# Double-depth staging for the attention and layer table writes, with the writer waiting directly on DMA completion, and projection loops in pairs of batches

A Trainium2 kernel in raw Bass, reviewed for correctness before it was run.

## The reference

~~~python
import numpy as np
import jax
import jax.numpy as jnp
def _softmax(x, axis=-1):
    return jax.nn.softmax(x, axis=axis)
def _gelu(x):
    return jax.nn.gelu(x, approximate=True)
def _silu(x):
    return jax.nn.silu(x)
def _sigmoid(x):
    return jax.nn.sigmoid(x)
def _layernorm(x, axis=-1, eps=1e-05):
    m = jnp.mean(x, axis=axis, keepdims=True)
    v = jnp.var(x, axis=axis, keepdims=True)
    return (x - m) / jnp.sqrt(v + eps)
def _scatter_add(tgt, idx, src, axis=0):
    return tgt.at[idx].add(src)
def _segment_sum(src, seg, n):
    return jax.ops.segment_sum(src, seg, n)
kernel_name = 'mk_gnn_preln_d2_gnn_r8_291909'
def setup_inputs(seed: int=0):
    np.random.seed(seed)
    _w = jnp.asarray
    def _rec_inputs():
        import jax
        import jax.numpy as jnp
        _gk = jax.random.key(seed)
        x = -0.0003713 + 1 * jax.random.normal(jax.random.fold_in(_gk, 1), (6250, 256), jnp.float32)
        _s = jax.random.randint(jax.random.fold_in(_gk, 2), (50000,), 0, 6250, jnp.int32)
        _d = jax.random.randint(jax.random.fold_in(_gk, 3), (50000,), 0, 6250, jnp.int32)
        _loop = jnp.arange(6250, dtype=jnp.int32)
        src = jnp.concatenate([_s, _d, _loop])
        dst = jnp.concatenate([_d, _s, _loop])
        _o = jnp.argsort(dst, stable=True)
        src = src[_o]
        dst = dst[_o]
        return (x, src, dst)
    x, src, dst = _rec_inputs()
    def _L0_gnn_setup():
        import jax, jax.numpy as jnp
        import numpy as np
        N_NODES = 6250
        N_EDGES = 100000
        D_IN = 256
        D_OUT = 64
        N_HEADS = 4
        key = jax.random.key(seed)
        k1, k2, k3, k4 = jax.random.split(key, 4)
        x = jax.random.normal(k1, (N_NODES, D_IN), dtype=jnp.float32)
        W = jax.random.normal(k2, (N_HEADS, D_IN, D_OUT), dtype=jnp.float32) * np.sqrt(2.0 / (D_IN + D_OUT))
        a = jax.random.normal(k3, (N_HEADS, 2 * D_OUT), dtype=jnp.float32) * np.sqrt(2.0 / (2 * D_OUT + 1))
        edge_index = jax.random.randint(k4, (N_EDGES, 2), 0, N_NODES, dtype=jnp.int32)
        return {'x': x, 'W': W, 'a': a, 'edge_index': edge_index}
    _L0_gnn_all = _L0_gnn_setup()
    _L0_gnn_in = {k: v for k, v in _L0_gnn_all.items() if k in ('W', 'a')}
    del _L0_gnn_all
    def _L1_gnn_setup():
        import jax, jax.numpy as jnp
        import numpy as np
        N_NODES = 6250
        N_EDGES = 100000
        D = 256
        GD_STEPS = 5
        key = jax.random.key(seed)
        k1, k2, k3, k4 = jax.random.split(key, 4)
        x = jax.random.normal(k1, (N_NODES, D), dtype=jnp.float32)
        edge_index = jax.random.randint(k2, (2, N_EDGES), 0, N_NODES, dtype=jnp.int64)
        scale = 1.0 / np.sqrt(D)
        W0 = jax.random.normal(k3, (GD_STEPS, D, D), dtype=jnp.float32) * scale
        W1 = jax.random.normal(k4, (GD_STEPS, D, D), dtype=jnp.float32) * scale
        return {'x': x, 'edge_index': edge_index, 'W0': W0, 'W1': W1}
    _L1_gnn_all = _L1_gnn_setup()
    _L1_gnn_in = {k: v for k, v in _L1_gnn_all.items() if k in ('W0', 'W1')}
    del _L1_gnn_all
    return {'x': x, 'src': src, 'dst': dst, 'L0_gnn_W': _L0_gnn_in['W'], 'L0_gnn_a': _L0_gnn_in['a'], 'L1_gnn_W0': _L1_gnn_in['W0'], 'L1_gnn_W1': _L1_gnn_in['W1']}
def reference(x, src, dst, L0_gnn_W, L0_gnn_a, L1_gnn_W0, L1_gnn_W1):
    import jax
    import jax.numpy as jnp
    def _L0_gnn_ref(x, W, a, edge_index):
        import jax, jax.numpy as jnp
        import numpy as np
        N_NODES = 6250
        N_EDGES = 100000
        D_IN = 256
        D_OUT = 64
        N_HEADS = 4
        rows = edge_index[:, 0]
        cols = edge_index[:, 1]
        h = jnp.einsum('nd,hdo->hno', x, W)
        a1, a2 = (a[:, :D_OUT], a[:, D_OUT:])
        s1 = jnp.einsum('hno,ho->hn', h, a1)
        s2 = jnp.einsum('hno,ho->hn', h, a2)
        e = jax.nn.leaky_relu(s1[:, rows] + s2[:, cols], negative_slope=0.2)
        seg_max = jax.vmap(lambda v: jax.ops.segment_max(v, rows, num_segments=N_NODES))(e)
        ex = jnp.exp(e - seg_max[:, rows])
        seg_sum = jax.vmap(lambda v: jax.ops.segment_sum(v, rows, num_segments=N_NODES))(ex)
        alpha = ex / seg_sum[:, rows]
        msg = alpha[:, :, None] * h[:, cols]
        out = jax.vmap(lambda m: jax.ops.segment_sum(m, rows, num_segments=N_NODES))(msg)
        out = jax.nn.relu(out)
        return jnp.transpose(out, (1, 0, 2)).reshape(N_NODES, N_HEADS * D_OUT)
    def _L1_gnn_ref(x, edge_index, W0, W1):
        import jax, jax.numpy as jnp
        import numpy as np
        N_NODES = 6250
        N_EDGES = 100000
        D = 256
        GD_STEPS = 5
        n = x.shape[0]
        row, col = (edge_index[0], edge_index[1])
        deg = jax.ops.segment_sum(jnp.ones((edge_index.shape[1],), dtype=x.dtype), col, num_segments=n)
        dinv = jnp.where(deg > 0, jax.lax.rsqrt(jnp.where(deg > 0, deg, 1.0)), 0.0)
        norm = (dinv[row] * dinv[col])[:, None]
        steps = W0.shape[0]
        for k in range(steps):
            agg = jax.ops.segment_sum(x[row] * norm, col, num_segments=n)
            x = x @ W0[k].T + agg @ W1[k].T
        return x
    edge_index = jnp.stack([src, dst])
    edge_index_t = jnp.stack([src, dst], axis=1)
    h = jnp.maximum(_layernorm(x, axis=-1), 0.0)
    x = x + _L0_gnn_ref(h, L0_gnn_W, L0_gnn_a, edge_index_t)
    h = jnp.maximum(_layernorm(x, axis=-1), 0.0)
    x = x + _L1_gnn_ref(h, edge_index, L1_gnn_W0, L1_gnn_W1)
    return x
_drawn_inputs = setup_inputs
def setup_inputs(seed=0):
    import zlib
    import numpy as np
    out = dict(_drawn_inputs(seed))
    spreads = {}
    factors = {}
    for name, (base, spread) in spreads.items():
        noise = np.random.default_rng([zlib.crc32(name.encode()), seed]).standard_normal(out[name].shape)
        drawn = base * np.exp(spread * noise) if base else spread * noise
        out[name] = jnp.asarray(drawn.astype(out[name].dtype))
    for name, factor in factors.items():
        out[name] = (out[name] * factor).astype(out[name].dtype)
    return out
~~~

## The kernel before

This version passed the check below.

Parts that the change does not touch are left out, as marked.

~~~python
import concourse.bass as bass
from concourse import mybir
F32 = mybir.dt.float32
BF16 = mybir.dt.bfloat16
I32 = mybir.dt.int32
ALU = mybir.AluOpType
ACT = mybir.ActivationFunctionType
AX = mybir.AxisListType
P = 128
N, D = 6250, 256
HEADS, DH = 4, 64
E = 106250
LAYERS = 5
EPS = 1e-5
NT = -(-N // P)
LAST = N - (NT - 1) * P
ET = -(-E // P)
GROUP = 4
RING = 4
BODY = GROUP * RING
PER = 832
STEPS = PER
BODIES = STEPS // BODY
SC = -(-STEPS // P)
SPAD = SC * P
U = 7
NB = NT // U
HD = D + HEADS
PX = HD + HEADS
SU = 8
SGROUPS = PER // SU
FAR = 100000
NEG = -1e30
FULL, PART = (ET - 1) // P * P, (ET - 1) % P
REST = E - (ET - 1) * P
RUNS, RUNS_REST = E // PER, E % PER
BANKS = 4
CREDIT = BANKS
AHEAD = 2
W = 2 * P
DG = 4
def program(nc, x, src, dst, w_att, a_att, w0t, w1t, out):
    def sb(name, shape, dt=F32):
        return nc.alloc_sbuf_tensor(name, shape, dt)
    def dram(name, shape, dt=F32):
        return nc.dram_tensor(name, shape, dt, kind="Internal").ap()
    att_table = dram("att_table", (NT * P, D))
    s2_table = dram("s2_table", (NT * P, HEADS))
    runmax_table = dram("runmax_table", (P * PER, HEADS))
# ... lines 50 to 52 left out
    X = sb("X", [P, NT, D])
    RES = sb("RES", [P, NT * D])
    ACC = sb("ACC", [P, (NT + 1) * HD])
# ... lines 56 to 129 left out
    hot_hi = deg_hot[:, :, DG * P:dw].rearrange("p b (s m) -> p b s m", m=NT)
    acc_nodes = ACC[:].rearrange("p (n f) -> p n f", f=HD)
    acc_feats = ACC[:, 0:(NT + 1) * D].rearrange("p (c n m) -> p c n m", c=2, m=P)
    stats = ybuf[:].rearrange("p u f -> p (u f)")[:, 0:NT * 6].rearrange("p (n k) -> p n k", k=6)
    res3 = RES[:].rearrange("p (n f) -> p n f", f=D)
    sums_now = [rows[:, u, 0:D].rearrange("p (c m) -> p c m", c=2) for u in range(U)]
    psum = nc.alloc_psum_tensor("psum", [P, 2 * BANKS, 512], F32)
    agg, tps, dps = psum[:, 0:BANKS, :], psum[:, BANKS:BANKS + 2, :], psum[:, BANKS + 2:BANKS + 4, :]
    stage_ps = [agg[:, b, 0:D] for b in range(4)] + [tps[:, 0, 0:D], tps[:, 1, 0:D], dps[:, 1, 0:D]]
    S = nc.alloc_semaphore
    cleared, consts = S("cleared"), S("consts")
    edge_in, x_in, w_in, a_in, lay_in = S("edge_in"), S("x_in"), S("w_in"), S("a_in"), S("lay_in")
    dve_step, pool_step = S("dve_step"), S("pool_step")
    steps_f, stepsT, steps_copied = S("steps_f"), S("stepsT"), S("steps_copied")
    hot_ready, hot_counted = S("hot_ready"), S("hot_counted")
    plan_ready = S("plan_ready")
    wext_ready = S("wext_ready")
    var_ready, std_ready, norm_ready = S("var_ready"), S("std_ready"), S("norm_ready")
    h_ready, h_tr, hT_ready, proj_ready, proj_copied, att_sent, batch_out, table1 = (
        S("h_ready"), S("h_tr"), S("hT_ready"), S("proj_ready"), S("proj_copied"), S("att_sent"), S("batch_out"), S("table1"))
    s2idx_ready, s2_saved = S("s2idx_ready"), S("s2_saved")
    s2_landed = [S("s2_landed0"), S("s2_landed1")]
    fresh_ready = S("fresh_ready")
    onehot_ready, step_summed, step_added = S("onehot_ready"), S("step_summed"), S("step_added")
    idx_ready = S("idx_ready")
    rows_landed = [S(f"rows_landed{h}") for h in range(RING)]
    deg_ready, cum_ready, pos_ready = S("deg_ready"), S("cum_ready"), S("pos_ready")
    carry_ready, carryT, carry_done, carry_back = S("carry_ready"), S("carryT"), S("carry_done"), S("carry_back")
    runmax_ready, runmax_out, nbr_in, sc_ready = S("runmax_ready"), S("runmax_out"), S("nbr_in"), S("sc_ready")
    zeros_ready, zeros_out, values_out, run_in = S("zeros_ready"), S("zeros_out"), S("values_out"), S("run_in")
    p_ready, p_out, prow_in, prowT, pstep_ready, p_placed, weighted, weighted_last = (
        S("p_ready"), S("p_out"), S("prow_in"), S("prowT"), S("pstep_ready"), S("p_placed"), S("weighted"), S("weighted_last"))
    gap_ready = S("gap_ready")
    acc_free, acc_clear, res_ready = S("acc_free"), S("acc_clear"), S("res_ready")
    x0_ready, y_ready, y_sent, y_batch = S("x0_ready"), S("y_ready"), S("y_sent"), S("y_batch")
    table_ready = S("table_ready")
    w_layer = S("w_layer")
    z_copy, z_tr, z_copyT, z_ps, z_done = S("z_copy"), S("z_tr"), S("z_copyT"), S("z_ps"), S("z_done")
    passes_added = S("passes_added")
    g_copy, g_ps, g_x = S("g_copy"), S("g_ps"), S("g_x")
    out_ready, out_sent = S("out_ready"), S("out_sent")
    Q_ATT, Q_LAYER = 0, 1
    def step_tiles(engine, body):
        _, tiles = nc.values_load_multi_w_load_instructions(
            ntile[0:1, bass.ds(body * BODY, BODY)], engines=(engine,), min_val=0, max_val=NT - 1,
            skip_runtime_bounds_check_because="a node's tile, held under NT when the windows are made")
        return tiles
    with nc.Block() as block:
        @block.sync
        def _(sp):
            sp.nop(nofuse=True).then_inc(batch_out, 1)
            sp.nop(nofuse=True).then_inc(y_batch, 1)
            sp.wait_ge(cleared, 1)
            for v, chk in ((dst, dchk), (src, schk)):
                sp.dma_start(chk[:, 0:SC - 1, :], v[0:FULL * P].rearrange("(c p e) -> p c e", p=P, e=P)).then_inc(edge_in, 16)
                sp.dma_start(chk[0:PART, SC - 1, :], v[FULL * P:(FULL + PART) * P].rearrange("(p e) -> p e", e=P)).then_inc(edge_in, 16)
                sp.dma_start(chk[PART:PART + 1, SC - 1, 0:REST], v[(ET - 1) * P:E].rearrange("(p e) -> p e", p=1)).then_inc(edge_in, 16)
            sp.dma_start(X[:, 0:NT - 1, :], x[0:(NT - 1) * P, :].rearrange("(n p) f -> p n f", p=P)).then_inc(x_in, 16)
# ... lines 188 to 190 left out
            for v, lay in ((src, sidx), (dst, dcur)):
                sp.dma_start(lay[0:RUNS, 0:PER], v[0:RUNS * PER].rearrange("(p j) -> p j", j=PER)).then_inc(lay_in, 16)
                sp.dma_start(lay[RUNS:RUNS + 1, 0:RUNS_REST], v[RUNS * PER:E].rearrange("(p j) -> p j", p=1)).then_inc(lay_in, 16)
            sp.dma_start(dprev[0:1, 1:PER], dst[0:PER - 1].rearrange("(p j) -> p j", p=1)).then_inc(lay_in, 16)
            sp.dma_start(dprev[1:RUNS, :], dst[PER - 1:RUNS * PER - 1].rearrange("(p j) -> p j", j=PER)).then_inc(lay_in, 16)
            sp.dma_start(dprev[RUNS:RUNS + 1, 0:RUNS_REST + 1], dst[RUNS * PER - 1:E].rearrange("(p j) -> p j", p=1)).then_inc(lay_in, 16)
            with sp.Fori(0, NB) as i:
                for u in range(U):
                    sp.wait_ge(proj_copied, i * U + u + 1 + 2)
                    sp.dma_start(att_table[bass.ds((i * U + u) * P, P), :], ybuf[:, u, 0:D]).then_inc(att_sent, 16)
                    sp.dma_start(s2_table[bass.ds((i * U + u) * P, P), :], ybuf[:, u, D:HD]).then_inc(att_sent, 16)
                sp.wait_ge(att_sent, (i + 1) * (U * 32))
                sp.nop(nofuse=True).then_inc(batch_out, 1)
            sp.wait_ge(zeros_ready, 1)
            sp.dma_start(run_table[0:P * PER, :].rearrange("(p j) h -> p (j h)", p=P), accf[:, 0:PER * 2 * HEADS]).then_inc(zeros_out, 16)
            sp.wait_ge(runmax_ready, 1)
            sp.dma_start(runmax_table.rearrange("(p j) h -> p j h", p=P), runmax).then_inc(runmax_out, 16)
            sp.wait_ge(values_out, 16 * NT)
            sp.dma_start(run, run_table[0:P * PER, :].rearrange("(p j) h -> p j h", p=P)).then_inc(run_in, 16)
# ... lines 210 to 213 left out
                w = min(P, STEPS - c * P)
                sp.dma_start(prow[0:w, c, :, :].rearrange("p e h -> p (e h)"), p_table[c * P:c * P + w, :]).then_inc(prow_in, 16)
            sp.dma_start(wB[:], w1t[0:1].rearrange("l (c p) f -> p (l c) f", p=P)).then_inc(w_layer, 16)
            sp.wait_ge(proj_ready, NT + 2)
            sp.dma_start(wA[:, :, 0:D], w0t[0:1].rearrange("l (c p) f -> p (l c) f", p=P)).then_inc(w_layer, 16)
            def send_y(k):
                with sp.Fori(0, NB) as i:
                    for u in range(U):
                        sp.wait_ge(y_ready, k * NT + i * U + u + 1)
                        sp.dma_start(y_table[bass.ds((i * U + u) * P, P), :], ybuf[:, u, 0:D]).then_inc(y_sent, 16)
                    sp.wait_ge(y_sent, (k * NB + i + 1) * (U * 16))
                    sp.nop(nofuse=True).then_inc(y_batch, 1)
            send_y(0)
            with sp.Fori(1, LAYERS) as k:
                send_y(k)
                sp.wait_ge(g_ps, k * NT + U)
                sp.dma_start(wA[:, :, 0:D], w0t[bass.ds(k, 1)].rearrange("l (c p) f -> p (l c) f", p=P)).then_inc(w_layer, 16)
                sp.dma_start(wB[:], w1t[bass.ds(k, 1)].rearrange("l (c p) f -> p (l c) f", p=P)).then_inc(w_layer, 16)
            send_y(LAYERS)
            for c in range(U):
                sp.wait_ge(out_ready, c + 1)
                t0, t1 = c * NB, (c + 1) * NB
                if c < U - 1:
                    sp.dma_start(out[t0 * P:t1 * P, :].rearrange("(n p) f -> p n f", p=P), X[:, t0:t1, :]).then_inc(out_sent, 16)
                else:
                    sp.dma_start(out[t0 * P:(NT - 1) * P, :].rearrange("(n p) f -> p n f", p=P), X[:, t0:NT - 1, :]).then_inc(out_sent, 16)
                    sp.dma_start(out[(NT - 1) * P:N, :], X[0:LAST, NT - 1, :]).then_inc(out_sent, 16)
            sp.wait_ge(out_sent, 16 * (U + 1))
        @block.gpsimd
        def _(pool):
# ... lines 244 to 246 left out
            pool.memset(tri, 1.0).then_inc(pool_step, 1)
            pool.wait_ge(pool_step, 1)
            pool.affine_select(out=ident[:], in_=ident[:], compare_op=ALU.not_equal, fill=1.0, base=0,
                               pattern=[[-1, P]], channel_multiplier=1)
            pool.affine_select(out=tri, in_=tri, compare_op=ALU.is_ge, fill=0.0, base=0,
                               pattern=[[1, P]], channel_multiplier=-1).then_inc(consts, 1)
            pool.wait_ge(batch_out, NB + 1)
            with pool.Fori(0, SGROUPS // 2) as i:
                for h in range(2):
                    pool.wait_ge(s2idx_ready, 2 * i + h + 1)
                    pool.nop(nofuse=True)
                    for u in range(SU):
                        pool.indirect_dma_start(s2_rows[:, h, u, :], None, s2_table,
                                                bass.IndirectOffsetOnAxis(ap=s2_idx[:, h, u:u + 1], axis=0)).then_inc(s2_landed[h], 16)
            pool.wait_ge(runmax_out, 16)
            pool.wait_ge(pos_ready, 1)
            for n in range(NT):
                pool.indirect_dma_start(nbr_max[:, n, :], None, runmax_table,
                                        bass.IndirectOffsetOnAxis(ap=last_edge[:, n:n + 1], axis=0)).then_inc(nbr_in, 16)
            def gather(q, table, width):
                with pool.Fori(0, BODIES) as i:
                    for h in range(RING):
                        pool.wait_ge(idx_ready, (q * BODIES + i) * RING + h + 1)
                        pool.nop(nofuse=True)
                        for u in range(GROUP):
                            pool.indirect_dma_start(rows[:, h * GROUP + u, 0:width], None, table,
                                                    bass.IndirectOffsetOnAxis(ap=gidx_now[:, h, u:u + 1], axis=0)).then_inc(rows_landed[h], 16)
            pool.wait_ge(sc_ready, 1)
            pool.wait_ge(zeros_out, 16)
            for n in range(NT):
                pool.indirect_dma_start(run_table, bass.IndirectOffsetOnAxis(ap=first_edge[:, n:n + 1], axis=0),
                                        node_sc[:, n, :, :].rearrange("p t a -> p (t a)"), None).then_inc(values_out, 16)
            gather(0, att_table, D)
            pool.wait_ge(acc_free, 1)
            pool.memset(ACC[:], 0.0).then_inc(acc_clear, 1)
            with pool.Fori(1, LAYERS + 1) as k:
                pool.wait_ge(y_batch, k * NB + 1)
                pool.nop(nofuse=True)
                gather(k, y_table, D)
                for i in range(NB):
                    pool.wait_ge(g_copy, (k - 1) * NT + (i + 1) * U)
                    pool.nop(nofuse=True)
                    pool.memset(acc_feats[:, :, i * U:(i + 1) * U, :], 0.0).then_inc(acc_clear, 1)
        @block.scalar
        def _(act):
            act.nop(nofuse=True).then_inc(hT_ready, 2)
            act.wait_ge(var_ready, 1)
            act.activation(rstd[:], rstd[:], ACT.Sqrt).then_inc(std_ready, 1)
            act.wait_ge(norm_ready, 1)
            with act.Fori(0, NB) as i:
                def normalise(u):
                    n = i * U + u
                    act.wait_ge(h_tr, n + (2 if u == 0 else 1))
                    act.nop(nofuse=True)
                    act.activation(tileS[:, u % 2, :], X[:, bass.ds(n, 1), :], ACT.Relu, bias=shift[:, bass.ds(n, 1)],
                                   scale=rstd[:, bass.ds(n, 1)]).then_inc(h_ready, 1)
                normalise(0)
                for u in range(U):
                    n = i * U + u
                    if u + 1 < U:
                        normalise(u + 1)
                    act.wait_ge(h_tr, n + 3)
                    act.wait_ge(proj_ready, n + (2 if u == 0 else 1))
                    act.activation(tileT[:, u % 2, :, :], tps[:, u % 2, 0:D].rearrange("p (c m) -> p c m", c=2), ACT.Copy).then_inc(hT_ready, 1)
            act.wait_ge(lay_in, 112)
            for h in range(2):
                act.activation(s2_idx[:, h, :], sidx[:, h * SU:(h + 1) * SU], ACT.Copy).then_inc(s2idx_ready, 1)
            with act.Fori(0, SGROUPS // 2) as i:
                for h in range(2):
                    act.wait_ge(s2_landed[h], (i + 1) * (16 * SU))
                    act.nop(nofuse=True)
                    act.activation(s2e[:, bass.ds((2 * i + h) * SU, SU), :], s2_rows[:, h, :, :], ACT.Copy).then_inc(s2_saved, 1)
                    act.activation(s2_idx[:, h, :], sidx[:, bass.ds((2 * i + h + 2) * SU, SU)], ACT.Copy).then_inc(s2idx_ready, 1)
            act.wait_ge(plan_ready, 1)
            act.activation(dinv[:], cum[:, 2, :], ACT.Sqrt).then_inc(std_ready, 1)
            for h in range(RING):
                act.activation(gidx_now[:, h, :], gidx[:, h * GROUP:(h + 1) * GROUP], ACT.Copy).then_inc(idx_ready, 1)
            def next_index(q, i, h):
                act.wait_ge(step_summed, ((q * BODIES + i) * RING + h + 1) * GROUP + CREDIT)
                act.nop(nofuse=True)
                act.activation(gidx_now[:, h, :], gidx[:, bass.ds((i * RING + h + RING) * GROUP, GROUP)], ACT.Copy).then_inc(idx_ready, 1)
            act.wait_ge(gap_ready, 1)
            act.activation(s2e, s2e, ACT.Exp).then_inc(p_ready, 1)
# ... lines 330 to 334 left out
            def weight_rows(i, h):
                j = i * RING + h
                act.activation(rows[:, h * GROUP:(h + 1) * GROUP, D:HD], pstep[:, bass.ds(j * GROUP, GROUP), :], ACT.Copy).then_inc(p_placed, 1)
                act.wait_ge(rows_landed[h], (i + 1) * (16 * GROUP))
                act.nop(nofuse=True)
                for s in range(GROUP):
                    for hd in range(HEADS - 1):
                        r = rows[:, h * GROUP + s, hd * DH:(hd + 1) * DH]
                        last = act.activation(r, r, ACT.Copy, scale=pflat[:, bass.ds((j * GROUP + s) * HEADS + hd, 1)])
                last.then_inc(weighted, 1)
            def attention_body(i, more):
# ... lines 346 to 351 left out
            weight_rows(0, 0)
            with act.Fori(0, BODIES - 1) as i:
                attention_body(i, True)
            attention_body(BODIES - 1, False)
            act.wait_ge(var_ready, 2)
            act.activation(rstd[:], rstd[:], ACT.Sqrt).then_inc(std_ready, 1)
            act.wait_ge(norm_ready, 2)
            with act.Fori(0, NT) as n:
                act.activation(X[:, bass.ds(n, 1), :], res3[:, bass.ds(n, 1), :], ACT.Relu, bias=shift[:, bass.ds(n, 1)],
                               scale=rstd[:, bass.ds(n, 1)]).then_inc(x0_ready, 1)
            act.wait_ge(x0_ready, NT)
            with act.Fori(1, LAYERS + 1) as k:
                act.wait_ge(g_x, (k - 1) * NT + U)
                act.nop(nofuse=True)
                def body(i, dense):
                    for h in range(RING):
                        next_index(Q_LAYER - 1 + k, i, h)
                        m = k * NT - NT + i
                        if dense and h == 0:
                            act.activation(tileS[:, 0, :], X[:, bass.ds(i, 1), :], ACT.Copy).then_inc(z_copy, 1)
                        if dense and h == 1:
                            act.wait_ge(z_tr, m + 1)
                            act.activation(tileT[:, 0, :, :], tps[:, 0, 0:D].rearrange("p (c m) -> p c m", c=2), ACT.Copy).then_inc(z_copyT, 1)
                        if dense and h == 2:
                            act.wait_ge(z_ps, m + 1)
                            act.nop(nofuse=True)
                            act.activation(X[:, bass.ds(i, 1), :], dps[:, 0, 0:D], ACT.Copy).then_inc(z_done, 1)
                with act.Fori(0, NT) as i:
                    body(i, True)
                with act.Fori(NT, BODIES) as i:
                    body(i, False)
                act.wait_ge(passes_added, k)
                act.nop(nofuse=True)
                with act.Fori(0, NB) as i:
                    for u in range(U):
                        n = i * U + u
                        act.wait_ge(g_ps, (k - 1) * NT + n + 1)
                        act.nop(nofuse=True)
                        act.activation(sums_now[u], acc_feats[:, :, bass.ds(n, 1), :], ACT.Copy).then_inc(g_copy, 1)
        @block.vector
        def _(dve):
# ... lines 393 to 403 left out
            nc.vector.memset(ones[:], 1.0)
            nc.vector.memset(zeros_b[:], 0.0)
            nc.vector.memset(zero[:], 0.0)
            nc.vector.memset(node_sc[:], 0.0).then_inc(cleared, 1)
            dve.engine_nop().then_inc(proj_copied, 2)
            def layernorm(tiles):
                with dve.Fori(0, NT) as n:
                    nc.vector.bn_stats(stats[:, bass.ds(n, 1), :], tiles[:, bass.ds(n, 1), :])
                link(dve.engine_nop())
                mean, var = meanvar[:, :, 0], meanvar[:, :, 1]
                link(nc.vector.tensor_tensor(var, stats[:, :, 1], stats[:, :, 4], ALU.subtract))
                link(nc.vector.tensor_tensor(var, var, var, ALU.mult))
                link(nc.vector.tensor_scalar(var, var, 0.25, EPS, ALU.mult, ALU.add))
                link(nc.vector.tensor_tensor(mean, stats[:, :, 2], stats[:, :, 5], ALU.add))
                link(nc.vector.scalar_tensor_tensor(rstd[:], mean, 1.0 / D, var, ALU.mult, ALU.add))
                link(nc.vector.tensor_tensor(mean, stats[:, :, 1], stats[:, :, 4], ALU.add))
                nc.vector.tensor_scalar(mean, mean, 0.5, None, ALU.mult).then_inc(var_ready, 1)
            def layernorm_end(count):
                dve.wait_ge(std_ready, count)
                link(nc.vector.reciprocal(rstd[:], rstd[:]))
                link(nc.vector.tensor_tensor(shift[:], meanvar[:, :, 0], rstd[:], ALU.mult))
                nc.vector.tensor_scalar(shift[:], shift[:], -1.0, None, ALU.mult).then_inc(norm_ready, 1)
            dve.wait_ge(edge_in, 96)
            dve.wait_ge(consts, 1)
            link(nc.vector.tensor_single_scalar(first_i[:], dchk[:, :, 0], 7, ALU.arith_shift_right))
            link(nc.vector.tensor_copy(first_f[:, 0, :], first_i[:]))
            link(nc.vector.tensor_scalar(first_f[:, 0, :], first_f[:, 0, :], float(NT - 1), None, ALU.min))
            nc.vector.tensor_scalar(first_f[:, 1, :], first_f[:, 0, :], -float(P), None, ALU.mult)
            nc.vector.tensor_copy(srowf, schk)
# ... lines 433 to 449 left out
            for b in range(2):
                w = (min(SC, 4 * b + 4) - 4 * b) * P
                nc.vector.tensor_copy(loc[:, b * 512:b * 512 + w], agg[:, b, 0:w])
                nc.vector.tensor_copy(gidx[:, b * 512:b * 512 + w], agg[:, 2 + b, 0:w])
                nc.vector.tensor_copy(ntile[:, b * 512:b * 512 + w], dps[0:1, b, 0:w])
                w = min(w, STEPS - b * 512)
                last = nc.vector.tensor_copy(dst_i[:, b * 512:b * 512 + w], tps[:, b, 0:w])
# ... lines 457 to 462 left out
            nc.vector.tensor_copy(dst_lo, drowi[:, 0, :])
            link(nc.vector.tensor_copy(dst_hi, drowi[:, 1, :]))
            nc.vector.memset(accf[:, 0:PER * 2 * HEADS], 0.0).then_inc(zeros_ready, 1)
            dve.wait_ge(lay_in, 112)
            link(nc.vector.tensor_tensor(fresh, dcur, dprev, ALU.not_equal))
            link(nc.vector.tensor_scalar(fresh, fresh, NEG, None, ALU.mult))
            with dve.Fori(0, NB) as i:
                dve.wait_ge(batch_out, i + 1)
                dve.nop(nofuse=True)
                for u in range(U):
                    n = i * U + u
                    dve.wait_ge(proj_ready, n + 3)
                    nc.vector.tensor_copy(ybuf[:, u, :], dps[:, u % 2, 0:HD])
                    nc.vector.tensor_copy(node_sc[:, bass.ds(n, 1), 0, :], dps[:, u % 2, HD:PX]).then_inc(proj_copied, 1)
            with dve.Fori(0, STEPS // DG // 2) as i:
                for b in range(2):
                    dve.wait_ge(hot_counted, 2 * i + b + 1)
                    col = bass.ds((2 * i + b) * DG, DG)
                    nc.vector.tensor_tensor(hot_lo[:, b, :, :], iota_free[:, 0:P].unsqueeze(1).broadcast_to([P, DG, P]),
                                            dst_lo[:, col].unsqueeze(2).broadcast_to([P, DG, P]), ALU.is_equal)
                    nc.vector.tensor_tensor(hot_hi[:, b, :, :], iota_free[:, 0:NT].unsqueeze(1).broadcast_to([P, DG, NT]),
# ... lines 484 to 487 left out
            def make_onehot(slot, col):
                nc.vector.tensor_scalar(onehot[:, slot, :], iota_free[:], loc[:, col], None, ALU.is_equal).then_inc(onehot_ready, 1)
            def step(q, i, s, n, add):
                T = (q * BODIES + i) * BODY + s
                dve.wait_ge(step_summed, T + AHEAD + 1)
                make_onehot((s + AHEAD) % BANKS, bass.ds(i * BODY + s + AHEAD, 1))
                dve.wait_ge(step_summed, T + 1 + CREDIT)
                dve.wait_ge(step_added, T + CREDIT)
# ... lines 496 to 499 left out
            def add_attention(n, b):
                t = acc_nodes[:, bass.ds(n, 2), :]
                return nc.vector.tensor_tensor(t, t, psum[:, 2 * b:2 * b + 2, 0:HD], ALU.add)
            def sum_body(q, i, add, between=None):
                for s, n in enumerate(step_tiles(mybir.EngineType.DVE, i)):
                    step(q, i, s, n, add)
                    if between and s % GROUP == 0:
                        between(s // GROUP + 1)
            def weight_last(i, h):
                r = rows[:, h * GROUP:(h + 1) * GROUP, (HEADS - 1) * DH:D]
                dve.wait_ge(rows_landed[h], (i + 1) * (16 * GROUP))
                nc.vector.tensor_tensor(r, r, pstep[:, bass.ds((i * RING + h) * GROUP, GROUP), HEADS - 1:HEADS].broadcast_to([P, GROUP, DH]),
                                        ALU.mult).then_inc(weighted_last, 1)
            dve.engine_nop().then_inc(step_added, CREDIT)
            dve.wait_ge(cum_ready, 1)
# ... lines 515 to 523 left out
            link(nc.vector.tensor_tensor(first_edge[:], cum[:, 0, :], cum[:, 1, :], ALU.add))
            nc.vector.tensor_scalar(cum[:, 2, :], degree[:, 0:NT], 1.0, None, ALU.max).then_inc(plan_ready, 1)
            dve.wait_ge(std_ready, 2)
            link(nc.vector.reciprocal(dinv[:], dinv[:]))
# ... lines 528 to 550 left out
            link(nc.vector.tensor_tensor(nbr_max, nbr_max, node_sc[:, 0:NT, 0, :], ALU.add))
            nc.vector.scalar_tensor_tensor(node_sc[:, 0:NT, 1, :], nbr_max, 0.2, nbr_max, ALU.mult, ALU.max).then_inc(sc_ready, 1)
            dve.wait_ge(run_in, 16)
            for v in range(2 * HEADS):
# ... lines 555 to 562 left out
            nc.vector.tensor_tensor_scan(carry_row[:, 2, 1:P + 1], carry_row[:, 1, 0:P], carry_row[:, 0, 0:P],
                                         0.0, ALU.mult, ALU.add).then_inc(carry_done, 1)
            dve.wait_ge(carry_back, 2)
            link(nc.vector.tensor_copy(carry_in[:], dps[:, 0, 0:2 * HEADS]))
# ... lines 567 to 571 left out
            link(nc.vector.tensor_tensor(s2e, s2e, run[:, :, HEADS:2 * HEADS], ALU.subtract))
            nc.vector.tensor_scalar(s2e, s2e, 0.0, None, ALU.min).then_inc(gap_ready, 1)
            dve.wait_ge(gap_ready, 1)
            nc.vector.memset(ACC[:], 0.0).then_inc(acc_clear, 1)
# ... lines 576 to 579 left out
            weight_last(0, 0)
            with dve.Fori(0, BODIES - 1) as i:
                sum_body(Q_ATT, i, add_attention, lambda h: weight_last(i, h) if h < RING else weight_last(i + 1, 0))
            sum_body(Q_ATT, BODIES - 1, add_attention, lambda h: weight_last(BODIES - 1, h) if h < RING else None)
            dve.wait_ge(step_added, STEPS + CREDIT)
            link(nc.vector.tensor_scalar(rden, acc_nodes[:, 0:NT, D:HD], 1e-30, None, ALU.max))
            link(nc.vector.reciprocal(rden, rden))
            a4v = acc_nodes[:, 0:NT, 0:D].rearrange("p n (a o) -> p n a o", a=HEADS)
            link(nc.vector.tensor_tensor(a4v, a4v, rden.unsqueeze(3).broadcast_to([P, NT, HEADS, DH]), ALU.mult))
            nc.vector.scalar_tensor_tensor(res3, acc_nodes[:, 0:NT, 0:D], 0.0, X[:], ALU.max, ALU.add).then_inc(acc_free, 1)
            dve.wait_ge(acc_free, 1)
            layernorm(res3)
            layernorm_end(3)
            with dve.Fori(0, NB) as i:
                dve.wait_ge(y_batch, i + 1)
                dve.nop(nofuse=True)
                for u in range(U):
                    n = i * U + u
                    dve.wait_ge(x0_ready, n + 1)
                    nc.vector.tensor_scalar(ybuf[:, u, 0:D], X[:, bass.ds(n, 1), :], dinv[:, bass.ds(n, 1)], None, ALU.mult).then_inc(y_ready, 1)
            dve.engine_nop().then_inc(g_x, U)
            with dve.Fori(1, LAYERS + 1) as k:
                dve.wait_ge(acc_clear, (k - 1) * NB + 2)
                dve.nop(nofuse=True)
                with dve.Fori(0, BODIES) as i:
                    sum_body(Q_LAYER - 1 + k, i, add_layer)
                dve.wait_ge(step_added, (k + 1) * STEPS + CREDIT)
                dve.nop(nofuse=True).then_inc(passes_added, 1)
                dve.wait_ge(z_done, k * NT)
                dve.nop(nofuse=True)
                with dve.Fori(0, NB) as i:
                    dve.wait_ge(y_batch, k * NB + i + 1)
                    dve.nop(nofuse=True)
                    def send_table(u):
                        n = i * U + u
                        dve.wait_ge(g_x, (k - 1) * NT + n + 1 + U)
                        nc.vector.tensor_scalar(ybuf[:, u, 0:D], X[:, bass.ds(n, 1), :], dinv[:, bass.ds(n, 1)], None, ALU.mult).then_inc(y_ready, 1)
                    for u in range(U):
                        n = i * U + u
                        dve.wait_ge(g_ps, (k - 1) * NT + n + 1 + U)
                        nc.vector.scalar_tensor_tensor(X[:, bass.ds(n, 1), :], stage_ps[u], dinv[:, bass.ds(n, 1)], X[:, bass.ds(n, 1), :],
                                                       ALU.mult, ALU.add).then_inc(g_x, 1)
                        if u > 0:
                            send_table(u - 1)
                    send_table(U - 1)
            dve.wait_ge(y_ready, (LAYERS + 1) * NT)
            for c in range(U):
                t = slice(c * NB, (c + 1) * NB)
                nc.vector.tensor_tensor(X[:, t, :], X[:, t, :], res3[:, t, :], ALU.add).then_inc(out_ready, 1)
        @block.tensor
        def _(pe):
            for sem, credit in ((h_tr, 2), (proj_ready, 2), (g_ps, U), (step_summed, CREDIT), (hot_counted, 2)):
                pe.nop(nofuse=True).then_inc(sem, credit)
            pe.wait_ge(steps_f, 1)
            for b in range(2):
                for c in range(4 * b, min(SC, 4 * b + 4)):
                    o = (c - 4 * b) * P
                    nc.tensor.transpose(agg[:, b, o:o + P], locf[:, c, :], ident[:])
                    nc.tensor.transpose(agg[:, 2 + b, o:o + P], srowf[:, c, :], ident[:])
                    nc.tensor.transpose(tps[:, b, o:o + P], drowf[:, c, :], ident[:])
                    last = nc.tensor.matmul(dps[0:1, b, o:o + P], first_f[:, 0, c:c + 1], ident[:], start=True, stop=True)
            last.then_inc(stepsT, 1)
            pe.wait_ge(wext_ready, 1)
            pe.wait_ge(steps_copied, 1)
            with pe.Fori(0, NB) as i:
                def turn(u):
                    n = i * U + u
                    pe.wait_ge(h_ready, n + 1)
                    pe.wait_ge(hT_ready, n + (2 if u == 0 else 1))
                    for c in range(2):
                        last = nc.tensor.transpose(tps[:, u % 2, c * P:(c + 1) * P], tileS[:, u % 2, c * P:(c + 1) * P], ident[:])
                    last.then_inc(h_tr, 1)
                turn(0)
                for u in range(U):
                    n = i * U + u
                    if u + 1 < U:
                        turn(u + 1)
                    pe.wait_ge(hT_ready, n + 3)
                    pe.wait_ge(proj_copied, n + (2 if u == 0 else 1))
                    for c in range(2):
                        last = nc.tensor.matmul(dps[:, u % 2, 0:PX], tileT[:, u % 2, c, :], wA[:, c, :], start=(c == 0), stop=(c == 1))
                    last.then_inc(proj_ready, 1)
            pe.wait_ge(steps_copied, 1)
            nc.tensor.matmul(agg[:, 0, 0:NT], zeros_b[:], zeros_b[:, 0:NT], start=True, stop=False)
            with pe.Fori(0, STEPS // DG // 2) as i:
                for b in range(2):
                    pe.wait_ge(hot_ready, 2 * i + b + 1)
                    for s in range(DG):
                        last = nc.tensor.matmul(agg[:, 0, 0:NT], hot_lo[:, b, s, :], hot_hi[:, b, s, :], start=False, stop=False)
                    last.then_inc(hot_counted, 1)
            nc.tensor.matmul(agg[:, 0, 0:NT], zeros_b[:], zeros_b[:, 0:NT], start=False, stop=True).then_inc(hot_counted, 1)
            pe.wait_ge(deg_ready, 1)
            nc.tensor.matmul(dps[:, 0, 0:NT], tri, degree[:, 0:NT], start=True, stop=True)
            nc.tensor.matmul(dps[:, 1, 0:NT], ones[:], degree[:, 0:NT], start=True, stop=True).then_inc(cum_ready, 1)
            pe.wait_ge(carry_ready, 1)
            nc.tensor.transpose(tps[0:HEADS, 0, 0:P], carry[:, 0, 0:HEADS], ident[:])
            nc.tensor.transpose(tps[0:HEADS, 1, 0:P], carry[:, 1, 0:HEADS], ident[:]).then_inc(carryT, 1)
            pe.wait_ge(carry_done, 1)
            nc.tensor.transpose(dps[:, 0, 0:HEADS], carry_row[0:HEADS, 2, 0:P], ident[0:HEADS, 0:HEADS]).then_inc(carry_back, 1)
            pe.wait_ge(carry_ready, 2)
            nc.tensor.transpose(tps[0:2 * HEADS, 0, 0:P], carry[:, 0, :], ident[:])
            nc.tensor.transpose(tps[0:2 * HEADS, 1, 0:P], carry[:, 1, :], ident[:]).then_inc(carryT, 1)
            pe.wait_ge(carry_done, 2)
            nc.tensor.transpose(dps[:, 0, 0:2 * HEADS], carry_row[:, 2, 0:P], ident[0:2 * HEADS, 0:2 * HEADS]).then_inc(carry_back, 1)
            pe.wait_ge(prow_in, 16 * SC)
            for c in range(SC):
# ... lines 686 to 692 left out
            with pe.Fori(0, BODIES) as i:
                for h in range(RING):
# ... lines 695 to 697 left out
                    for s in range(GROUP):
                        T = (Q_ATT * BODIES + i) * BODY + h * GROUP + s
# ... lines 700 to 705 left out
            with pe.Fori(1, LAYERS + 1) as k:
                pe.wait_ge(w_layer, 32 * k)
                pe.nop(nofuse=True)
                def body(i, dense):
                    for h in range(RING):
                        m = (k - 1) * NT + i
                        pe.wait_ge(rows_landed[h], (k * BODIES + i + 1) * (16 * GROUP))
                        for s in range(GROUP):
                            T = ((Q_LAYER - 1 + k) * BODIES + i) * BODY + h * GROUP + s
# ... lines 715 to 742 left out
def kernel(x, src, dst, L0_gnn_W, L0_gnn_a, L1_gnn_W0, L1_gnn_W1):
# ... lines 744 to 753 left out
    for name, a in laid_out.items():
        a = np.ascontiguousarray(a)
        arrays["in_" + name] = a
        args.append(nc.dram_tensor("in_" + name, a.shape, mybir.dt.from_np(a.dtype), kind="ExternalInput").ap())
    args.append(nc.dram_tensor("out_0", (N, D), F32, kind="ExternalOutput").ap())
# ... lines 759 to 762 left out
~~~

## The change

The change deepens the staging that carries node rows to the DRAM tables from 7 to 14 slots, taking the second half from slots 8 to 14 of the gather buffer `rows`, which is idle at those times. VectorE now waits on a per-half DMA semaphore before it refills a half. This removes SyncE's per-batch wait and its `batch_out`/`y_batch` relay, so filling one half overlaps with sending the other. Loops over the 49 node tiles run as three trips of 14 plus a tail of 7; the even trip length lets the projection pipeline drop its special wait at each batch start. The layernorm statistics loop and the X0 loop are also unrolled by seven.

~~~diff
--- before.py
+++ after.py
@@ -24,8 +24,11 @@
 SC = -(-STEPS // P)
 SPAD = SC * P
 U = 7
 NB = NT // U
+PAIR = 2 * U
+PAIRS = NT // PAIR
+SENT = U * 16
 HD = D + HEADS
 PX = HD + HEADS
 SU = 8
 SGROUPS = PER // SU
@@ -144,10 +147,10 @@
     hot_ready, hot_counted = S("hot_ready"), S("hot_counted")
     plan_ready = S("plan_ready")
     wext_ready = S("wext_ready")
     var_ready, std_ready, norm_ready = S("var_ready"), S("std_ready"), S("norm_ready")
-    h_ready, h_tr, hT_ready, proj_ready, proj_copied, att_sent, batch_out, table1 = (
-        S("h_ready"), S("h_tr"), S("hT_ready"), S("proj_ready"), S("proj_copied"), S("att_sent"), S("batch_out"), S("table1"))
+    h_ready, h_tr, hT_ready, proj_ready, proj_copied, att_sent = (
+        S("h_ready"), S("h_tr"), S("hT_ready"), S("proj_ready"), S("proj_copied"), [S("att_sent0"), S("att_sent1")])
     s2idx_ready, s2_saved = S("s2idx_ready"), S("s2_saved")
     s2_landed = [S("s2_landed0"), S("s2_landed1")]
     fresh_ready = S("fresh_ready")
     onehot_ready, step_summed, step_added = S("onehot_ready"), S("step_summed"), S("step_added")
@@ -160,10 +163,9 @@
     p_ready, p_out, prow_in, prowT, pstep_ready, p_placed, weighted, weighted_last = (
         S("p_ready"), S("p_out"), S("prow_in"), S("prowT"), S("pstep_ready"), S("p_placed"), S("weighted"), S("weighted_last"))
     gap_ready = S("gap_ready")
     acc_free, acc_clear, res_ready = S("acc_free"), S("acc_clear"), S("res_ready")
-    x0_ready, y_ready, y_sent, y_batch = S("x0_ready"), S("y_ready"), S("y_sent"), S("y_batch")
-    table_ready = S("table_ready")
+    x0_ready, y_ready, y_sent = S("x0_ready"), S("y_ready"), [S("y_sent0"), S("y_sent1")]
     w_layer = S("w_layer")
     z_copy, z_tr, z_copyT, z_ps, z_done = S("z_copy"), S("z_tr"), S("z_copyT"), S("z_ps"), S("z_done")
     passes_added = S("passes_added")
     g_copy, g_ps, g_x = S("g_copy"), S("g_ps"), S("g_x")
@@ -173,13 +175,19 @@
         _, tiles = nc.values_load_multi_w_load_instructions(
             ntile[0:1, bass.ds(body * BODY, BODY)], engines=(engine,), min_val=0, max_val=NT - 1,
             skip_runtime_bounds_check_because="a node's tile, held under NT when the windows are made")
         return tiles
+    def y_slot(u):
+        return ybuf[:, u, :] if u < U else rows[:, BODY // 2 + u - U, :]
+    def all_tiles(engine, body, peel):
+        if peel:
+            body(0, PAIR)
+        with engine.Fori(1 if peel else 0, PAIRS) as i:
+            body(i, PAIR)
+        body(PAIRS, U)
     with nc.Block() as block:
         @block.sync
         def _(sp):
-            sp.nop(nofuse=True).then_inc(batch_out, 1)
-            sp.nop(nofuse=True).then_inc(y_batch, 1)
             sp.wait_ge(cleared, 1)
             for v, chk in ((dst, dchk), (src, schk)):
                 sp.dma_start(chk[:, 0:SC - 1, :], v[0:FULL * P].rearrange("(c p e) -> p c e", p=P, e=P)).then_inc(edge_in, 16)
                 sp.dma_start(chk[0:PART, SC - 1, :], v[FULL * P:(FULL + PART) * P].rearrange("(p e) -> p e", e=P)).then_inc(edge_in, 16)
@@ -193,15 +201,15 @@
                 sp.dma_start(lay[RUNS:RUNS + 1, 0:RUNS_REST], v[RUNS * PER:E].rearrange("(p j) -> p j", p=1)).then_inc(lay_in, 16)
             sp.dma_start(dprev[0:1, 1:PER], dst[0:PER - 1].rearrange("(p j) -> p j", p=1)).then_inc(lay_in, 16)
             sp.dma_start(dprev[1:RUNS, :], dst[PER - 1:RUNS * PER - 1].rearrange("(p j) -> p j", j=PER)).then_inc(lay_in, 16)
             sp.dma_start(dprev[RUNS:RUNS + 1, 0:RUNS_REST + 1], dst[RUNS * PER - 1:E].rearrange("(p j) -> p j", p=1)).then_inc(lay_in, 16)
-            with sp.Fori(0, NB) as i:
-                for u in range(U):
-                    sp.wait_ge(proj_copied, i * U + u + 1 + 2)
-                    sp.dma_start(att_table[bass.ds((i * U + u) * P, P), :], ybuf[:, u, 0:D]).then_inc(att_sent, 16)
-                    sp.dma_start(s2_table[bass.ds((i * U + u) * P, P), :], ybuf[:, u, D:HD]).then_inc(att_sent, 16)
-                sp.wait_ge(att_sent, (i + 1) * (U * 32))
-                sp.nop(nofuse=True).then_inc(batch_out, 1)
+            def send_att(i, count):
+                for u in range(count):
+                    n = i * PAIR + u
+                    sp.wait_ge(proj_copied, n + 1 + 2)
+                    sp.dma_start(att_table[bass.ds(n * P, P), :], y_slot(u)[:, 0:D]).then_inc(att_sent[u // U], 16)
+                    sp.dma_start(s2_table[bass.ds(n * P, P), :], y_slot(u)[:, D:HD]).then_inc(att_sent[u // U], 16)
+            all_tiles(sp, send_att, False)
             sp.wait_ge(zeros_ready, 1)
             sp.dma_start(run_table[0:P * PER, :].rearrange("(p j) h -> p (j h)", p=P), accf[:, 0:PER * 2 * HEADS]).then_inc(zeros_out, 16)
             sp.wait_ge(runmax_ready, 1)
             sp.dma_start(runmax_table.rearrange("(p j) h -> p j h", p=P), runmax).then_inc(runmax_out, 16)
@@ -216,14 +224,14 @@
             sp.dma_start(wB[:], w1t[0:1].rearrange("l (c p) f -> p (l c) f", p=P)).then_inc(w_layer, 16)
             sp.wait_ge(proj_ready, NT + 2)
             sp.dma_start(wA[:, :, 0:D], w0t[0:1].rearrange("l (c p) f -> p (l c) f", p=P)).then_inc(w_layer, 16)
             def send_y(k):
-                with sp.Fori(0, NB) as i:
-                    for u in range(U):
-                        sp.wait_ge(y_ready, k * NT + i * U + u + 1)
-                        sp.dma_start(y_table[bass.ds((i * U + u) * P, P), :], ybuf[:, u, 0:D]).then_inc(y_sent, 16)
-                    sp.wait_ge(y_sent, (k * NB + i + 1) * (U * 16))
-                    sp.nop(nofuse=True).then_inc(y_batch, 1)
+                def send(i, count):
+                    for u in range(count):
+                        n = i * PAIR + u
+                        sp.wait_ge(y_ready, k * NT + n + 1)
+                        sp.dma_start(y_table[bass.ds(n * P, P), :], y_slot(u)[:, 0:D]).then_inc(y_sent[u // U], 16)
+                all_tiles(sp, send, False)
             send_y(0)
             with sp.Fori(1, LAYERS) as k:
                 send_y(k)
                 sp.wait_ge(g_ps, k * NT + U)
@@ -249,9 +257,10 @@
             pool.affine_select(out=ident[:], in_=ident[:], compare_op=ALU.not_equal, fill=1.0, base=0,
                                pattern=[[-1, P]], channel_multiplier=1)
             pool.affine_select(out=tri, in_=tri, compare_op=ALU.is_ge, fill=0.0, base=0,
                                pattern=[[1, P]], channel_multiplier=-1).then_inc(consts, 1)
-            pool.wait_ge(batch_out, NB + 1)
+            pool.wait_ge(att_sent[0], 2 * SENT * (PAIRS + 1))
+            pool.wait_ge(att_sent[1], 2 * SENT * PAIRS)
             with pool.Fori(0, SGROUPS // 2) as i:
                 for h in range(2):
                     pool.wait_ge(s2idx_ready, 2 * i + h + 1)
                     pool.nop(nofuse=True)
@@ -279,9 +288,10 @@
             gather(0, att_table, D)
             pool.wait_ge(acc_free, 1)
             pool.memset(ACC[:], 0.0).then_inc(acc_clear, 1)
             with pool.Fori(1, LAYERS + 1) as k:
-                pool.wait_ge(y_batch, k * NB + 1)
+                pool.wait_ge(y_sent[0], k * (SENT * (PAIRS + 1)))
+                pool.wait_ge(y_sent[1], k * (SENT * PAIRS))
                 pool.nop(nofuse=True)
                 gather(k, y_table, D)
                 for i in range(NB):
                     pool.wait_ge(g_copy, (k - 1) * NT + (i + 1) * U)
@@ -292,23 +302,24 @@
             act.nop(nofuse=True).then_inc(hT_ready, 2)
             act.wait_ge(var_ready, 1)
             act.activation(rstd[:], rstd[:], ACT.Sqrt).then_inc(std_ready, 1)
             act.wait_ge(norm_ready, 1)
-            with act.Fori(0, NB) as i:
+            def project(i, count):
                 def normalise(u):
-                    n = i * U + u
-                    act.wait_ge(h_tr, n + (2 if u == 0 else 1))
+                    n = i * PAIR + u
+                    act.wait_ge(h_tr, n + 1)
                     act.nop(nofuse=True)
                     act.activation(tileS[:, u % 2, :], X[:, bass.ds(n, 1), :], ACT.Relu, bias=shift[:, bass.ds(n, 1)],
                                    scale=rstd[:, bass.ds(n, 1)]).then_inc(h_ready, 1)
                 normalise(0)
-                for u in range(U):
-                    n = i * U + u
-                    if u + 1 < U:
+                for u in range(count):
+                    n = i * PAIR + u
+                    if u + 1 < count:
                         normalise(u + 1)
                     act.wait_ge(h_tr, n + 3)
-                    act.wait_ge(proj_ready, n + (2 if u == 0 else 1))
+                    act.wait_ge(proj_ready, n + 1)
                     act.activation(tileT[:, u % 2, :, :], tps[:, u % 2, 0:D].rearrange("p (c m) -> p c m", c=2), ACT.Copy).then_inc(hT_ready, 1)
+            all_tiles(act, project, False)
             act.wait_ge(lay_in, 112)
             for h in range(2):
                 act.activation(s2_idx[:, h, :], sidx[:, h * SU:(h + 1) * SU], ACT.Copy).then_inc(s2idx_ready, 1)
             with act.Fori(0, SGROUPS // 2) as i:
@@ -355,11 +366,13 @@
             attention_body(BODIES - 1, False)
             act.wait_ge(var_ready, 2)
             act.activation(rstd[:], rstd[:], ACT.Sqrt).then_inc(std_ready, 1)
             act.wait_ge(norm_ready, 2)
-            with act.Fori(0, NT) as n:
-                act.activation(X[:, bass.ds(n, 1), :], res3[:, bass.ds(n, 1), :], ACT.Relu, bias=shift[:, bass.ds(n, 1)],
-                               scale=rstd[:, bass.ds(n, 1)]).then_inc(x0_ready, 1)
+            with act.Fori(0, NB) as i:
+                for u in range(U):
+                    n = i * U + u
+                    act.activation(X[:, bass.ds(n, 1), :], res3[:, bass.ds(n, 1), :], ACT.Relu, bias=shift[:, bass.ds(n, 1)],
+                                   scale=rstd[:, bass.ds(n, 1)]).then_inc(x0_ready, 1)
             act.wait_ge(x0_ready, NT)
             with act.Fori(1, LAYERS + 1) as k:
                 act.wait_ge(g_x, (k - 1) * NT + U)
                 act.nop(nofuse=True)
@@ -406,10 +419,11 @@
             nc.vector.memset(zero[:], 0.0)
             nc.vector.memset(node_sc[:], 0.0).then_inc(cleared, 1)
             dve.engine_nop().then_inc(proj_copied, 2)
             def layernorm(tiles):
-                with dve.Fori(0, NT) as n:
-                    nc.vector.bn_stats(stats[:, bass.ds(n, 1), :], tiles[:, bass.ds(n, 1), :])
+                with dve.Fori(0, NB) as i:
+                    for u in range(U):
+                        nc.vector.bn_stats(stats[:, bass.ds(i * U + u, 1), :], tiles[:, bass.ds(i * U + u, 1), :])
                 link(dve.engine_nop())
                 mean, var = meanvar[:, :, 0], meanvar[:, :, 1]
                 link(nc.vector.tensor_tensor(var, stats[:, :, 1], stats[:, :, 4], ALU.subtract))
                 link(nc.vector.tensor_tensor(var, var, var, ALU.mult))
@@ -465,16 +479,18 @@
             nc.vector.memset(accf[:, 0:PER * 2 * HEADS], 0.0).then_inc(zeros_ready, 1)
             dve.wait_ge(lay_in, 112)
             link(nc.vector.tensor_tensor(fresh, dcur, dprev, ALU.not_equal))
             link(nc.vector.tensor_scalar(fresh, fresh, NEG, None, ALU.mult))
-            with dve.Fori(0, NB) as i:
-                dve.wait_ge(batch_out, i + 1)
-                dve.nop(nofuse=True)
-                for u in range(U):
-                    n = i * U + u
+            def copy_projection(i, count):
+                for u in range(count):
+                    n = i * PAIR + u
+                    if u % U == 0 and (not isinstance(i, int) or i > 0):
+                        dve.wait_ge(att_sent[u // U], i * (2 * SENT))
+                        dve.nop(nofuse=True)
                     dve.wait_ge(proj_ready, n + 3)
-                    nc.vector.tensor_copy(ybuf[:, u, :], dps[:, u % 2, 0:HD])
+                    nc.vector.tensor_copy(y_slot(u), dps[:, u % 2, 0:HD])
                     nc.vector.tensor_copy(node_sc[:, bass.ds(n, 1), 0, :], dps[:, u % 2, HD:PX]).then_inc(proj_copied, 1)
+            all_tiles(dve, copy_projection, True)
             with dve.Fori(0, STEPS // DG // 2) as i:
                 for b in range(2):
                     dve.wait_ge(hot_counted, 2 * i + b + 1)
                     col = bass.ds((2 * i + b) * DG, DG)
@@ -589,15 +605,17 @@
             nc.vector.scalar_tensor_tensor(res3, acc_nodes[:, 0:NT, 0:D], 0.0, X[:], ALU.max, ALU.add).then_inc(acc_free, 1)
             dve.wait_ge(acc_free, 1)
             layernorm(res3)
             layernorm_end(3)
-            with dve.Fori(0, NB) as i:
-                dve.wait_ge(y_batch, i + 1)
-                dve.nop(nofuse=True)
-                for u in range(U):
-                    n = i * U + u
+            def first_table(i, count):
+                for u in range(count):
+                    n = i * PAIR + u
+                    if u % U == 0 and (not isinstance(i, int) or i > 0):
+                        dve.wait_ge(y_sent[u // U], i * SENT)
+                        dve.nop(nofuse=True)
                     dve.wait_ge(x0_ready, n + 1)
-                    nc.vector.tensor_scalar(ybuf[:, u, 0:D], X[:, bass.ds(n, 1), :], dinv[:, bass.ds(n, 1)], None, ALU.mult).then_inc(y_ready, 1)
+                    nc.vector.tensor_scalar(y_slot(u)[:, 0:D], X[:, bass.ds(n, 1), :], dinv[:, bass.ds(n, 1)], None, ALU.mult).then_inc(y_ready, 1)
+            all_tiles(dve, first_table, True)
             dve.engine_nop().then_inc(g_x, U)
             with dve.Fori(1, LAYERS + 1) as k:
                 dve.wait_ge(acc_clear, (k - 1) * NB + 2)
                 dve.nop(nofuse=True)
@@ -606,23 +624,25 @@
                 dve.wait_ge(step_added, (k + 1) * STEPS + CREDIT)
                 dve.nop(nofuse=True).then_inc(passes_added, 1)
                 dve.wait_ge(z_done, k * NT)
                 dve.nop(nofuse=True)
-                with dve.Fori(0, NB) as i:
-                    dve.wait_ge(y_batch, k * NB + i + 1)
-                    dve.nop(nofuse=True)
-                    def send_table(u):
-                        n = i * U + u
+                def update(i, count):
+                    def next_table(u):
+                        n = i * PAIR + u
+                        if u % U == 0:
+                            dve.wait_ge(y_sent[u // U], (k * (PAIRS + 1 - u // U) + i) * SENT)
+                            dve.nop(nofuse=True)
                         dve.wait_ge(g_x, (k - 1) * NT + n + 1 + U)
-                        nc.vector.tensor_scalar(ybuf[:, u, 0:D], X[:, bass.ds(n, 1), :], dinv[:, bass.ds(n, 1)], None, ALU.mult).then_inc(y_ready, 1)
-                    for u in range(U):
-                        n = i * U + u
+                        nc.vector.tensor_scalar(y_slot(u)[:, 0:D], X[:, bass.ds(n, 1), :], dinv[:, bass.ds(n, 1)], None, ALU.mult).then_inc(y_ready, 1)
+                    for u in range(count):
+                        n = i * PAIR + u
                         dve.wait_ge(g_ps, (k - 1) * NT + n + 1 + U)
-                        nc.vector.scalar_tensor_tensor(X[:, bass.ds(n, 1), :], stage_ps[u], dinv[:, bass.ds(n, 1)], X[:, bass.ds(n, 1), :],
+                        nc.vector.scalar_tensor_tensor(X[:, bass.ds(n, 1), :], stage_ps[u % U], dinv[:, bass.ds(n, 1)], X[:, bass.ds(n, 1), :],
                                                        ALU.mult, ALU.add).then_inc(g_x, 1)
                         if u > 0:
-                            send_table(u - 1)
-                    send_table(U - 1)
+                            next_table(u - 1)
+                    next_table(count - 1)
+                all_tiles(dve, update, False)
             dve.wait_ge(y_ready, (LAYERS + 1) * NT)
             for c in range(U):
                 t = slice(c * NB, (c + 1) * NB)
                 nc.vector.tensor_tensor(X[:, t, :], X[:, t, :], res3[:, t, :], ALU.add).then_inc(out_ready, 1)
@@ -640,26 +660,27 @@
                     last = nc.tensor.matmul(dps[0:1, b, o:o + P], first_f[:, 0, c:c + 1], ident[:], start=True, stop=True)
             last.then_inc(stepsT, 1)
             pe.wait_ge(wext_ready, 1)
             pe.wait_ge(steps_copied, 1)
-            with pe.Fori(0, NB) as i:
+            def project(i, count):
                 def turn(u):
-                    n = i * U + u
+                    n = i * PAIR + u
                     pe.wait_ge(h_ready, n + 1)
-                    pe.wait_ge(hT_ready, n + (2 if u == 0 else 1))
+                    pe.wait_ge(hT_ready, n + 1)
                     for c in range(2):
                         last = nc.tensor.transpose(tps[:, u % 2, c * P:(c + 1) * P], tileS[:, u % 2, c * P:(c + 1) * P], ident[:])
                     last.then_inc(h_tr, 1)
                 turn(0)
-                for u in range(U):
-                    n = i * U + u
-                    if u + 1 < U:
+                for u in range(count):
+                    n = i * PAIR + u
+                    if u + 1 < count:
                         turn(u + 1)
                     pe.wait_ge(hT_ready, n + 3)
-                    pe.wait_ge(proj_copied, n + (2 if u == 0 else 1))
+                    pe.wait_ge(proj_copied, n + 1)
                     for c in range(2):
                         last = nc.tensor.matmul(dps[:, u % 2, 0:PX], tileT[:, u % 2, c, :], wA[:, c, :], start=(c == 0), stop=(c == 1))
                     last.then_inc(proj_ready, 1)
+            all_tiles(pe, project, False)
             pe.wait_ge(steps_copied, 1)
             nc.tensor.matmul(agg[:, 0, 0:NT], zeros_b[:], zeros_b[:, 0:NT], start=True, stop=False)
             with pe.Fori(0, STEPS // DG // 2) as i:
                 for b in range(2):
~~~

## The check

The check is the build for the chip, then a run in the instruction-level simulator with its race detector on. The run must end, and the outputs must be finite and agree with the reference within bounds. The ways it can end:

A. it passes
B. a data race: two accesses to the same memory (SBUF, PSUM or DRAM) that nothing orders, a PSUM bank conflict among them
C. a semaphore race: a wait that different increments can meet, or an increment or clear that is not ordered with a wait and can change what the wait sees
D. deadlock or hang: instructions wait on each other for ever, whether the build finds the cycle, the simulator stops, or the run times out
E. NaN or inf turns up in an output or on the way
F. wrong values: finite, but they differ from the reference by more than the check allows
G. a read of memory that was never written or still holds another tile's data, or an access out of bounds
H. the build refuses the kernel: no space, an operand or instruction that the hardware rules do not allow, or a check of the builder such as low-precision accumulation
I. the chip stops the program with an error

## The review, before the run

**Trip counts.** NT = 49, U = 7, PAIR = 14, PAIRS = 3 and SENT = 112. `all_tiles` covers 3·14 tiles and then `body(PAIRS, U)` covers tiles 42 to 48. With `peel`, trip 0 is a Python integer, `Fori(1, 3)` runs trips 1 and 2, and the tail is integer 3. All 49 tiles are covered once, and DRAM offsets end at 49·128.

**`att_sent`.** Each tile issues two DMAs of 16, so a half contributes 224 per trip.
- Half 0 totals 4·224 = 896 and half 1 totals 3·224 = 672. These match the gpsimd waits `2 * SENT * (PAIRS + 1)` and `2 * SENT * PAIRS`.
- VectorE waits for `i * (2 * SENT)` before refilling a half. Trip i's DMAs on that half need a `proj_copied` increment that follows this wait.
- The semaphore therefore cannot exceed the target early, and reaching it means every earlier DMA of that half has landed.

**`y_sent`.** Each pass adds 448 to half 0 and 336 to half 1.
- `(k * (PAIRS + 1 - u // U) + i) * SENT` gives (4k+i)·112 and (3k+i)·112, both exact.
- The gpsimd waits are k·448 and k·336. Sends of pass k need gather k to have been consumed, so no later increment can satisfy them.
- The tail uses only half 0 and waits for (4k+3)·112.

**`rows` as staging.**
- `y_slot` uses slots 8 to 14. `sums_now` uses 0 to 6, so ScalarE's staging copies do not overlap.
- In the projection phase, the first gather into `rows` comes after gpsimd's two `att_sent` waits. ScalarE's writes to columns D:HD also follow those two waits, through `s2_landed`.
- After attention, and after each layer, VectorE has waited on `step_summed` for the last step. TensorE's reads, and the weighting before them, are therefore finished.
- The next gather into these slots waits on both `y_sent` totals, so the sends have finished reading.

**`ybuf` and `stats`.** The second layernorm overwrites the start of `ybuf`. The last attention sends are ordered before it through gpsimd, `rows_landed` and VectorE. The unwaited first trips are safe because no earlier send can still be pending.

**Projection parity.** With 7 tiles per trip, slot 0 followed slot 6, which explains the old `2 if u == 0`. With 14, u%2 equals n%2, including the tail at n = 42.
- The previous user of `tileS`, `tileT`, `tps` or `dps` is always tile n−2.
- With a credit of 2, completing tile n−2 leaves the counter at n+1, exactly the new wait for `h_tr`, `hT_ready`, `proj_ready` and `proj_copied`.
- Neighbouring tiles use different PSUM banks, so the shorter waits bring no bank conflict.

**`update`.** `stage_ps[u % U]` matches n%7, because 14 is a multiple of 7. `next_table` waits on `g_x` for its own tile. `y_ready` ends at 6·49, as the final VectorE wait needs. Each `y_sent` wait counts only sends whose `y_ready` VectorE gave before it, so these waits form no wait cycle.

**DRAM tables.** Rewrites of `y_table` follow `y_ready`, which follows consumption of the whole previous gather. Reads wait on the send totals.

**Unrolled loops.** The `bn_stats` and X0 loops keep the same indices and total increments. The arithmetic is unchanged.

**Least trusted place.** The slots `rows[:, BODY // 2 + u - U, :]` deserve the least trust, because the allocation lines are not shown. `tensor_copy(y_slot(u), dps[:, u % 2, 0:HD])` needs the last dimension of `rows` to be HD. The uses of `D:HD` suggest it. No setup scratch such as `deg_hot` or `sidx` may live in slots 8 to 14 during projection. RES and ACC look large enough for that scratch.

A smaller doubt is that the last 14 DMAs into `y_table` in layer 5 are never waited on. Nothing reads that table or overwrites their sources afterwards, and the output DMAs are issued later. Integer `bass.ds` offsets already occur in `weight_last(0, 0)`. The longer unroll adds registers, but `sum_body` already unrolls 16 steps.

Chances: A 77%, B 8%, C 4%, D 2%, E 1%, F 2%, G 2%, H 4%, I 0%.

Forecast: A

## The result

The version passed the check.

## Why

**One semaphore per half keeps the counts exact.** Both halves can be in flight at once, so the sends go to `att_sent[u // U]` and `y_sent[u // U]`.
- In the projection each tile issues two DMAs of 16, so a half gains 7·2·16 = 224 per trip. VectorE refills a half at `dve.wait_ge(att_sent[u // U], i * (2 * SENT))`, which is i·224.
- The next increments of that half need a `proj_copied` that VectorE gives only after this wait. The value therefore cannot exceed the target before the wait passes, and reaching it means every earlier send of the half has landed.
- With one semaphore for both halves, completions of half 1 could have met the wait meant for half 0, and a slot could have been overwritten while its DMA still read it (not run). The Trainium skill, page "DMA: Bandwidth & Descriptors", asks for one semaphore per in-flight slot for this reason.

**The halves have different totals.** Tiles 0 to 41 fill three pairs and tiles 42 to 48 fill half 0 alone. A pass gives `y_sent[0]` 4·112 = 448 and `y_sent[1]` 3·112 = 336.
- The line `(k * (PAIRS + 1 - u // U) + i) * SENT` gives (4k+i)·112 and (3k+i)·112, and the gpsimd waits use k·448 and k·336.
- Using the factor 4 for both halves would ask half 1 for 448 in layer 1 when only 336 had been sent. The further sends depend on VectorE passing that wait, so the kernel would hang (not run).

**An even trip makes the short waits right.** The loop now runs 14 tiles a trip, so `u % 2` equals n % 2, also in the tail from n = 42. The previous user of a slot is tile n−2. Once tiles 0 to n−2 are done, the counter with its credit of 2 is n+1, which is the wait in `act.wait_ge(h_tr, n + 1)` and its three companions. With seven tiles a trip, slot 0 would follow slot 6, which has the same parity. A wait of n+1 would then allow tile n−1 to be still in use (not run).

**The borrowed slots are idle when they are used.** `rows[:, BODY // 2 + u - U, :]` covers slots 8 to 14, and `sums_now` covers 0 to 6.
- Before the first gather into `rows`, gpsimd waits on both `att_sent` totals. ScalarE writes columns `D:HD` only after its `s2_landed` waits, which follow from those.
- After a gather pass, VectorE's steps have each waited on `step_summed`, so TensorE has finished reading. The next gather waits on both `y_sent` totals.
- An offset of 0 instead of `BODY // 2` would have put the sends on the slots that ScalarE fills through `sums_now` (not run).

**The DRAM tables are ordered too.** gpsimd waits on the full send totals before it reads. A rewrite of `y_table` follows `y_ready`, which VectorE gives only after the whole previous gather has been consumed.

**Not settled.** The allocation of `rows` and `ybuf` and several setup lines are not printed. That no scratch shares slots 8 to 14 during projection rests on the passing run with its race detector, not on a line. No timing is shown, so the gain from the deeper staging is open.

## On a chip

The simulator pass does not show how much the sends really overlap with the refills on a chip. The ordering relies on waits for full completion totals, which by the Trainium skill's page "DMA: Bandwidth & Descriptors" mean that the data has landed. By the code, no wait counts the last 14 of layer 5's sends into `y_table` (tiles 35 to 48); what SyncE waits for after them is the output DMAs, issued later.

## The review in hindsight

The forecast was right. Two steps decided it. The first was the count of each half per trip and per pass, including the tail that uses only half 0, set against the waits on `att_sent` and `y_sent` (the review did not spell out the `i * SENT` wait in `first_table`). The second was the parity argument: "With 14, u%2 equals n%2, including the tail at n = 42". That turned the removal of the special `2 if u == 0` wait from a suspicion into a checked equality.

The review also closed the reuse of `rows` in both directions, before the first gather and after each pass.

One step was weaker than the rest. "RES and ACC look large enough for that scratch" is a guess about lines that are left out, and size alone would not show where the scratch lives. The review named this place as the one it trusted least, which was fair. The pass is consistent with the guess but does not prove it.

## What to carry to other kernels

When a staging buffer is split into halves that are in flight together, give each half its own completion semaphore and recount the totals per half, since a short tail can make them differ. When a loop's trip length changes, recompute which tile used each alternating slot last; an odd trip breaks the parity at the seam and an even one keeps it. When idle memory is borrowed, find the wait that ends the old use and the wait that holds back the next owner.
